# Shorter last-chunk tail, a feature-major merge turned by PE transposes, split x loads, PE warm-up matmuls and a new store hand-back

A Trainium2 kernel in raw Bass, reviewed for correctness before it was run.

## The reference

~~~python
import numpy as np
import jax
import jax.numpy as jnp
def _softmax(x, axis=-1):
    return jax.nn.softmax(x, axis=axis)
def _gelu(x):
    return jax.nn.gelu(x, approximate=True)
def _silu(x):
    return jax.nn.silu(x)
def _sigmoid(x):
    return jax.nn.sigmoid(x)
def _layernorm(x, axis=-1, eps=1e-05):
    m = jnp.mean(x, axis=axis, keepdims=True)
    v = jnp.var(x, axis=axis, keepdims=True)
    return (x - m) / jnp.sqrt(v + eps)
def _scatter_add(tgt, idx, src, axis=0):
    return tgt.at[idx].add(src)
def _segment_sum(src, seg, n):
    return jax.ops.segment_sum(src, seg, n)
kernel_name = 'mk_adj_resnorm_d1_adj_r2_9d6381'
def setup_inputs(seed: int=0):
    np.random.seed(seed)
    _w = jnp.asarray
    def _rec_inputs():
        import jax
        import jax.numpy as jnp
        _gk = jax.random.key(seed)
        x = -0.0005207 + 1.001 * jax.random.normal(jax.random.fold_in(_gk, 1), (4096, 128), jnp.float32)
        _w = (1.0 + jnp.arange(4096, dtype=jnp.float32)) ** (-0.5)
        _w = _w / _w.mean()
        _pij = jnp.clip(0.000488281 * _w[:, None] * _w[None, :], 0.0, 1.0)
        _a = jax.random.uniform(jax.random.fold_in(_gk, 2), (4096, 4096)) < _pij
        _a = jnp.logical_or(_a, jnp.eye(4096, dtype=bool))
        _af = _a.astype(jnp.float32)
        _af = _af * jax.random.uniform(jax.random.fold_in(_gk, 3), (4096, 4096), jnp.float32, 0.05, 1)
        adj = _af
        return (x, adj)
    x, adj = _rec_inputs()
    def _L0_gnn_setup():
        import jax, jax.numpy as jnp
        import numpy as np
        N = 4096
        D = 128
        L = 3
        def _cxin_conv(x, a, eps, W, b):
            ax = a @ x
            h = ax + (1.0 + eps[0]) * ax
            for i in range(L):
                h = jax.nn.relu(h @ W[i].T + b[i])
            return h
        key = jax.random.key(seed)
        ks = jax.random.split(key, 8)
        s = 1.0 / np.sqrt(D)
        return {'x1': jax.random.normal(ks[0], (N, D), jnp.float32), 'x2': jax.random.normal(ks[1], (N, D), jnp.float32), 'G1': jax.random.uniform(ks[2], (N, N), jnp.float32), 'G2': jax.random.uniform(ks[3], (N, N), jnp.float32), 'eps1': jnp.zeros((1,), jnp.float32), 'eps2': jnp.zeros((1,), jnp.float32), 'W1': jax.random.normal(ks[4], (L, D, D), jnp.float32) * s, 'b1': jnp.zeros((L, D), jnp.float32), 'W2': jax.random.normal(ks[5], (L, D, D), jnp.float32) * s, 'b2': jnp.zeros((L, D), jnp.float32), 'Wm': jax.random.normal(ks[6], (D, 2 * D), jnp.float32) * (1.0 / np.sqrt(2 * D)), 'bm': jnp.zeros((D,), jnp.float32)}
    _L0_gnn_all = _L0_gnn_setup()
    _L0_gnn_in = {k: v for k, v in _L0_gnn_all.items() if k in ('x2', 'eps1', 'eps2', 'W1', 'b1', 'W2', 'b2', 'Wm', 'bm')}
    del _L0_gnn_all
    return {'x': x, 'adj': adj, 'L0_gnn_x2': _L0_gnn_in['x2'], 'L0_gnn_eps1': _L0_gnn_in['eps1'], 'L0_gnn_eps2': _L0_gnn_in['eps2'], 'L0_gnn_W1': _L0_gnn_in['W1'], 'L0_gnn_b1': _L0_gnn_in['b1'], 'L0_gnn_W2': _L0_gnn_in['W2'], 'L0_gnn_b2': _L0_gnn_in['b2'], 'L0_gnn_Wm': _L0_gnn_in['Wm'], 'L0_gnn_bm': _L0_gnn_in['bm']}
def reference(x, adj, L0_gnn_x2, L0_gnn_eps1, L0_gnn_eps2, L0_gnn_W1, L0_gnn_b1, L0_gnn_W2, L0_gnn_b2, L0_gnn_Wm, L0_gnn_bm):
    import jax
    import jax.numpy as jnp
    def _L0_gnn_ref(x1, x2, G1, G2, eps1, eps2, W1, b1, W2, b2, Wm, bm):
        import jax, jax.numpy as jnp
        import numpy as np
        N = 4096
        D = 128
        L = 3
        def _cxin_conv(x, a, eps, W, b):
            ax = a @ x
            h = ax + (1.0 + eps[0]) * ax
            for i in range(L):
                h = jax.nn.relu(h @ W[i].T + b[i])
            return h
        out1 = _cxin_conv(x1, G1, eps1, W1, b1)
        out2 = _cxin_conv(x2, G2, eps2, W2, b2)
        merged = jnp.concatenate((out1, out2), axis=1)
        return merged @ Wm.T + bm
    x = _layernorm(x + _L0_gnn_ref(x, L0_gnn_x2, adj, adj, L0_gnn_eps1, L0_gnn_eps2, L0_gnn_W1, L0_gnn_b1, L0_gnn_W2, L0_gnn_b2, L0_gnn_Wm, L0_gnn_bm), axis=-1)
    return x
_drawn_inputs = setup_inputs
def setup_inputs(seed=0):
    import zlib
    import numpy as np
    out = dict(_drawn_inputs(seed))
    spreads = {'L0_gnn_b1': (0.0, 0.1), 'L0_gnn_b2': (0.0, 0.1), 'L0_gnn_bm': (0.0, 0.1)}
    factors = {}
    for name, (base, spread) in spreads.items():
        noise = np.random.default_rng([zlib.crc32(name.encode()), seed]).standard_normal(out[name].shape)
        drawn = base * np.exp(spread * noise) if base else spread * noise
        out[name] = jnp.asarray(drawn.astype(out[name].dtype))
    for name, factor in factors.items():
        out[name] = (out[name] * factor).astype(out[name].dtype)
    return out
~~~

## The kernel before

This version passed the check below.

~~~python
from contextlib import ExitStack
import concourse.bass as bass
from concourse import mybir
ALU = mybir.AluOpType
ACT = mybir.ActivationFunctionType
F32 = mybir.dt.float32
F32R = mybir.dt.float32r
P = 128
N = 4096
D = 128
LAYERS = 3
T = N // P
COLS = 512
CHUNKS = N // COLS
TILES = COLS // P
GSLOTS = 2
GROUPS = T // GSLOTS
GCOLS = GSLOTS * COLS
RING = 8
LOADS = 4
LAG = 3
STEPS = GROUPS + LAG
XSLOTS = 4
XPIECES = T // XSLOTS
XCOLS = XSLOTS * D
XPG = XSLOTS // GSLOTS
EPS = 1e-5
NW = 2 * LAYERS + 2
def build(nc, x1, x2, adj, wts, bias, eps, bm, out):
    with ExitStack() as ctx:
        def sb(name, shape, dt=F32):
            return ctx.enter_context(nc.sbuf_tensor(name, shape, dt))
        def pb(name, shape):
            return ctx.enter_context(nc.psum_tensor(name, shape, F32))
        def sem(name):
            return ctx.enter_context(nc.semaphore(name))
        x1_sb = sb("x1_sb", [P, T * D])
        x2_in = sb("x2_in", [P, 2, XCOLS])
        x_hi = sb("x_hi", [P, 2, T * D], F32R)
        x_lo = sb("x_lo", [P, 2, T * D], F32R)
        a_in = sb("a_in", [P, LOADS, GCOLS])
        a_hi = sb("a_hi", [P, RING, GCOLS], F32R)
        a_lo = sb("a_lo", [P, RING, GCOLS], F32R)
        w_in = sb("w_in", [P, NW, D])
        w_hi = sb("w_hi", [P, NW, D], F32R)
        w_lo = sb("w_lo", [P, NW, D], F32R)
        bias_sb = sb("bias_sb", [P, 2 * LAYERS])
        eps_sb = sb("eps_sb", [P, 2])
        gain = sb("gain", [P, 2])
        bm_sb = sb("bm_sb", [P, D])
        ln_eps = sb("ln_eps", [P, 1])
        h = sb("h", [P, 2, COLS])
        h_hi = sb("h_hi", [P, 2, COLS], F32R)
        h_lo = sb("h_lo", [P, 2, COLS], F32R)
        y = sb("y", [P, COLS])
        stats = sb("stats", [P, TILES, 6])
        mv = sb("mv", [P, TILES, 2])
        std = sb("std", [P, TILES])
        rstd = sb("rstd", [P, TILES])
        normed = sb("normed", [P, COLS])
        acc = [pb(f"acc{b}", [P, COLS]) for b in range(2)]
        mlp = [pb(f"mlp{b}", [P, COLS]) for b in range(2)]
        merged = pb("merged", [P, COLS])
        a_loaded = [sem(f"a_loaded{s}") for s in range(LOADS)]
        x_loaded = [sem(f"x_loaded{s}") for s in range(2)]
        w_loaded = sem("w_loaded")
        small_loaded = sem("small_loaded")
        bm_loaded = sem("bm_loaded")
        a_hi_ready = sem("a_hi_ready")
        a_lo_ready = sem("a_lo_ready")
        group_used = sem("group_used")
        x_hi_ready = sem("x_hi_ready")
        x_lo_ready = sem("x_lo_ready")
        w_hi_ready = sem("w_hi_ready")
        w_lo_ready = sem("w_lo_ready")
        gain_ready = sem("gain_ready")
        ln_eps_ready = sem("ln_eps_ready")
        residual_ready = sem("residual_ready")
        acc1_done = sem("acc1_done")
        layer_done = [sem(f"layer_done{b}") for b in range(2)]
        h_ready = [sem(f"h_ready{b}") for b in range(2)]
        h_hi_ready = [sem(f"h_hi_ready{b}") for b in range(2)]
        h_lo_ready = [sem(f"h_lo_ready{b}") for b in range(2)]
        merge_done = sem("merge_done")
        y_ready = sem("y_ready")
        stats_ready = sem("stats_ready")
        var_ready = sem("var_ready")
        std_ready = sem("std_ready")
        rstd_ready = sem("rstd_ready")
        norm_ready = sem("norm_ready")
        stored = sem("stored")
        adj_rows = adj.rearrange("c g p n -> (c g p) n")
        x1_pieces = x1.rearrange("(p j t) d -> j p (t d)", p=P, j=XPIECES)
        x2_pieces = x2.rearrange("(p j t) d -> j p (t d)", p=P, j=XPIECES)
        out_chunks = out.rearrange("(p c t) d -> p c (t d)", p=P, c=CHUNKS)
        block = ctx.enter_context(nc.Block())
        @block.sync
        def _(sp):
            def load_group(c, g):
                if isinstance(c, int) and c == 0:
                    if g >= LOADS:
                        sp.wait_ge(a_lo_ready, g - LOADS + 1)
                else:
                    sp.wait_ge(a_lo_ready, c * GROUPS + (g - LOADS + 1))
                sp.dma_start(a_in[:, g % LOADS, :],
                             adj_rows[bass.ds((c * GROUPS + g) * P, P), :]).then_inc(a_loaded[g % LOADS], 16)
            def load_x(j):
                if j >= 2:
                    sp.wait_ge(x_lo_ready, 2 * (j - 1))
                sp.dma_start(x1_sb[:, j * XCOLS:(j + 1) * XCOLS], x1_pieces[j]).then_inc(x_loaded[j % 2], 16)
                sp.dma_start(x2_in[:, j % 2, :], x2_pieces[j]).then_inc(x_loaded[j % 2], 16)
            load_x(0)
            load_group(0, 0)
            load_group(0, 1)
            load_x(1)
            for g in range(2, GROUPS):
                load_group(0, g)
                if g % XPG == 1 and g // XPG + 1 < XPIECES:
                    load_x(g // XPG + 1)
                if g == 5:
                    sp.dma_start(w_in[:, :, :], wts).then_inc(w_loaded, 16)
            with sp.Fori(1, CHUNKS) as c:
                for g in range(GROUPS):
                    load_group(c, g)
        @block.gpsimd
        def _(pool):
            nc.gpsimd.memset(ln_eps[:, :], EPS).then_inc(ln_eps_ready, 1)
            pool.dma_start(bias_sb[:, :], bias).then_inc(small_loaded, 16)
            pool.dma_start(eps_sb[:, :], eps.to_broadcast([P, 2])).then_inc(small_loaded, 16)
            pool.dma_start(bm_sb[:, :], bm.to_broadcast([P, D])).then_inc(bm_loaded, 16)
            pool.wait_ge(bm_loaded, 16)
            pool.wait_ge(x_hi_ready, 2 * XPIECES)
            pool.wait_ge(x_lo_ready, 2 * XPIECES)
            for t in range(T):
                nc.gpsimd.tensor_tensor(x1_sb[:, t * D:(t + 1) * D], x1_sb[:, t * D:(t + 1) * D], bm_sb[:, :],
                                        ALU.add).then_inc(residual_ready, 1)
            with pool.Fori(0, CHUNKS) as m:
                pool.wait_ge(norm_ready, (m + 1) * TILES)
                pool.dma_start(out_chunks[:, bass.ds(m, 1), :], normed[:, :]).then_inc(stored, 16)
            pool.wait_ge(stored, 16 * CHUNKS)
        @block.tensor
        def _(pe):
            def accumulate(b, c, g):
                if b == 0:
                    pe.wait_ge(a_lo_ready, c * GROUPS + g + 1)
                if isinstance(c, int) and c == 0:
                    if g % XPG == 0:
                        pe.wait_ge(x_lo_ready, 2 * (g // XPG) + b + 1)
                elif g == 0:
                    pe.wait_ge(h_ready[b], (c - 1) * (LAYERS + 1) + 1)
                s = g % RING
                for u in range(GSLOTS):
                    t = g * GSLOTS + u
                    wh = x_hi[:, b, t * D:(t + 1) * D]
                    wl = x_lo[:, b, t * D:(t + 1) * D]
                    ah = a_hi[:, s, u * COLS:(u + 1) * COLS]
                    al = a_lo[:, s, u * COLS:(u + 1) * COLS]
                    nc.tensor.matmul(acc[b][:, :], wh, ah, start=(t == 0), stop=False)
                    nc.tensor.matmul(acc[b][:, :], wh, al, start=False, stop=False)
                    last = nc.tensor.matmul(acc[b][:, :], wl, ah, start=False, stop=(t == T - 1))
                return last
            def layer(b, m, l):
                pe.wait_ge(w_lo_ready, 1)
                pe.wait_ge(h_lo_ready[b], m * (LAYERS + 1) + l + 1)
                k = b * LAYERS + l
                nc.tensor.matmul(mlp[b][:, :], w_hi[:, k, :], h_hi[:, b, :], start=True, stop=False)
                nc.tensor.matmul(mlp[b][:, :], w_hi[:, k, :], h_lo[:, b, :], start=False, stop=False)
                nc.tensor.matmul(mlp[b][:, :], w_lo[:, k, :], h_hi[:, b, :], start=False,
                                 stop=True).then_inc(layer_done[b], 1)
            def merge(m):
                for b in range(2):
                    pe.wait_ge(h_lo_ready[b], (m + 1) * (LAYERS + 1))
                for j in range(TILES):
                    o = merged[:, j * D:(j + 1) * D]
                    for b in range(2):
                        k = 2 * LAYERS + b
                        hh = h_hi[:, b, j * P:(j + 1) * P]
                        hl = h_lo[:, b, j * P:(j + 1) * P]
                        nc.tensor.matmul(o, hh, w_hi[:, k, :], start=(b == 0), stop=False)
                        nc.tensor.matmul(o, hh, w_lo[:, k, :], start=False, stop=False)
                        last = nc.tensor.matmul(o, hl, w_hi[:, k, :], start=False, stop=(b == 1))
                last.then_inc(merge_done, 1)
            def mlp_step(m, s):
                if 3 <= s < 3 + 2 * LAYERS:
                    layer((s - 3) % 2, m, (s - 3) // 2)
                if s == 10:
                    merge(m)
            def chunk(c, m):
                for s in range(STEPS):
                    if s < GROUPS:
                        last = accumulate(0, c, s)
                        if s == GROUPS - 1:
                            last.then_inc(acc1_done, 1)
                    if s >= LAG:
                        accumulate(1, c, s - LAG).then_inc(group_used, 1)
                    if m is not None:
                        mlp_step(m, s)
            chunk(0, None)
            with pe.Fori(1, CHUNKS) as c:
                chunk(c, c - 1)
            for s in range(STEPS):
                mlp_step(CHUNKS - 1, s)
        @block.scalar
        def _(act):
            def x_high(j, b):
                if b == 0:
                    act.wait_ge(x_loaded[j % 2], 32 * (j // 2 + 1))
                src = x1_sb[:, j * XCOLS:(j + 1) * XCOLS] if b == 0 else x2_in[:, j % 2, :]
                nc.scalar.copy(x_hi[:, b, j * XCOLS:(j + 1) * XCOLS], src).then_inc(x_hi_ready, 1)
            def a_high(c, g):
                s = g % RING
                act.wait_ge(a_loaded[g % LOADS], c * (16 * GROUPS // LOADS) + 16 * (g // LOADS + 1))
                if not (isinstance(c, int) and c == 0 and g < RING):
                    act.wait_ge(group_used, c * GROUPS + (g - RING + 1))
                nc.scalar.copy(a_hi[:, s, :], a_in[:, g % LOADS, :]).then_inc(a_hi_ready, 1)
            def take_acc(b, m):
                if b == 0:
                    act.wait_ge(acc1_done, m + 1)
                else:
                    act.wait_ge(group_used, (m + 1) * GROUPS)
                nc.scalar.activation(h[:, b, :], acc[b][:, :], ACT.Copy,
                                     scale=gain[:, b:b + 1]).then_inc(h_ready[b], 1)
            def take_layer(b, m, l):
                act.wait_ge(layer_done[b], m * LAYERS + l + 1)
                k = b * LAYERS + l
                nc.scalar.activation(h[:, b, :], mlp[b][:, :], ACT.Relu,
                                     bias=bias_sb[:, k:k + 1]).then_inc(h_ready[b], 1)
            def deviation(m):
                act.wait_ge(var_ready, (m + 1) * TILES)
                nc.scalar.activation(std[:, :], mv[:, :, 1], ACT.Sqrt, bias=ln_eps[:, 0:1]).then_inc(std_ready, 1)
            def mlp_step(m, g):
                if g == 1:
                    take_acc(0, m)
                if g == 4:
                    take_acc(1, m)
                if 6 <= g < 6 + 2 * LAYERS:
                    take_layer((g - 6) % 2, m, (g - 6) // 2)
                if g == 14:
                    deviation(m)
            for g in range(GROUPS):
                if g % XPG == 0:
                    x_high(g // XPG, 0)
                a_high(0, g)
                if g % XPG == 0:
                    x_high(g // XPG, 1)
                if g == 8:
                    act.wait_ge(w_loaded, 16)
                    nc.scalar.copy(w_hi[:, :, :], w_in[:, :, :]).then_inc(w_hi_ready, 1)
            act.wait_ge(ln_eps_ready, 1)
            act.wait_ge(gain_ready, 1)
            with act.Fori(1, CHUNKS) as c:
                for g in range(GROUPS):
                    a_high(c, g)
                    mlp_step(c - 1, g)
            for g in range(GROUPS):
                mlp_step(CHUNKS - 1, g)
        @block.vector
        def _(dve):
            def x_low(j, b):
                dve.wait_ge(x_hi_ready, 2 * j + b + 1)
                cols = slice(j * XCOLS, (j + 1) * XCOLS)
                src = x1_sb[:, cols] if b == 0 else x2_in[:, j % 2, :]
                nc.vector.tensor_tensor(x_lo[:, b, cols], src, x_hi[:, b, cols].bitcast(F32),
                                        ALU.subtract).then_inc(x_lo_ready, 1)
            def a_low(c, g):
                s = g % RING
                dve.wait_ge(a_hi_ready, c * GROUPS + g + 1)
                nc.vector.tensor_tensor(a_lo[:, s, :], a_in[:, g % LOADS, :], a_hi[:, s, :].bitcast(F32),
                                        ALU.subtract).then_inc(a_lo_ready, 1)
            def split_h(b, m, n):
                count = m * (LAYERS + 1) + n + 1
                dve.wait_ge(h_ready[b], count)
                nc.vector.tensor_copy(h_hi[:, b, :], h[:, b, :]).then_inc(h_hi_ready[b], 1)
                dve.wait_ge(h_hi_ready[b], count)
                nc.vector.tensor_tensor(h_lo[:, b, :], h[:, b, :], h_hi[:, b, :].bitcast(F32),
                                        ALU.subtract).then_inc(h_lo_ready[b], 1)
            def statistics(m):
                dve.wait_ge(merge_done, m + 1)
                nc.vector.tensor_tensor(y[:, :], merged[:, :], x1_sb[:, bass.ds(m * COLS, COLS)],
                                        ALU.add).then_inc(y_ready, 1)
                dve.wait_ge(y_ready, m + 1)
                for j in range(TILES):
                    nc.vector.bn_stats(stats[:, j, :], y[:, j * D:(j + 1) * D]).then_inc(stats_ready, 1)
                dve.wait_ge(stats_ready, (m + 1) * TILES)
            def variances(m):
                for j in range(TILES):
                    nc.vector.bn_aggr(mv[:, j, :], stats[:, j, :]).then_inc(var_ready, 1)
            def normalise(m):
                dve.wait_ge(std_ready, m + 1)
                nc.vector.reciprocal(rstd[:, :], std[:, :]).then_inc(rstd_ready, 1)
                dve.wait_ge(rstd_ready, m + 1)
                dve.wait_ge(stored, m * 16)
                for j in range(TILES):
                    nc.vector.tensor_scalar(normed[:, j * D:(j + 1) * D], y[:, j * D:(j + 1) * D],
                                            mv[:, j, 0:1], rstd[:, j:j + 1], ALU.subtract,
                                            ALU.mult).then_inc(norm_ready, 1)
            def mlp_step(m, g):
                if g == 1:
                    split_h(0, m, 0)
                if g == 4:
                    split_h(1, m, 0)
                if 6 <= g < 6 + 2 * LAYERS:
                    split_h((g - 6) % 2, m, (g - 6) // 2 + 1)
                if g == 13:
                    statistics(m)
                if g == 14:
                    variances(m)
                if g == 15:
                    normalise(m)
            for g in range(GROUPS):
                if g % XPG == 0:
                    x_low(g // XPG, 0)
                a_low(0, g)
                if g % XPG == 0:
                    x_low(g // XPG, 1)
                if g == 6:
                    dve.wait_ge(small_loaded, 32)
                    nc.vector.tensor_scalar(gain[:, :], eps_sb[:, :], 1.0, 1.0, ALU.add,
                                            ALU.add).then_inc(gain_ready, 1)
                if g == 9:
                    dve.wait_ge(w_hi_ready, 1)
                    nc.vector.tensor_tensor(w_lo[:, :, :], w_in[:, :, :], w_hi[:, :, :].bitcast(F32),
                                            ALU.subtract).then_inc(w_lo_ready, 1)
            dve.wait_ge(residual_ready, T)
            with dve.Fori(1, CHUNKS) as c:
                for g in range(GROUPS):
                    a_low(c, g)
                    mlp_step(c - 1, g)
            for g in range(GROUPS):
                mlp_step(CHUNKS - 1, g)
def kernel(x, adj, L0_gnn_x2, L0_gnn_eps1, L0_gnn_eps2, L0_gnn_W1, L0_gnn_b1, L0_gnn_W2, L0_gnn_b2,
           L0_gnn_Wm, L0_gnn_bm):
    import numpy as np
    import concourse.bacc as bacc
    from concourse.bass_utils import run_bass_kernel_spmd
    f = np.ascontiguousarray
    a = np.asarray(adj).reshape(P, CHUNKS, TILES, P, GROUPS, GSLOTS)
    a = f(a.transpose(1, 4, 3, 5, 2, 0)).reshape(CHUNKS, GROUPS, P, GCOLS)
    w1, w2, wm = np.asarray(L0_gnn_W1), np.asarray(L0_gnn_W2), np.asarray(L0_gnn_Wm)
    w = f(np.concatenate([w1, w2, wm.reshape(D, 2, D).transpose(1, 0, 2)]).transpose(2, 0, 1))
    b = f(np.concatenate([np.asarray(L0_gnn_b1), np.asarray(L0_gnn_b2)]).T)
    e = np.concatenate([np.asarray(L0_gnn_eps1), np.asarray(L0_gnn_eps2)]).reshape(1, 2)
    arrays = {"x1": f(x), "x2": f(L0_gnn_x2), "adj_t": a, "wts": w, "bias": b, "eps": f(e),
              "bm": f(L0_gnn_bm).reshape(1, D)}
    nc = bacc.Bacc("TRN2", target_bir_lowering=False, num_devices=1)
    ins = [nc.dram_tensor(k, v.shape, mybir.dt.from_np(v.dtype), kind="ExternalInput").ap()
           for k, v in arrays.items()]
    out = nc.dram_tensor("out", (N, D), F32, kind="ExternalOutput").ap()
    build(nc, *ins, out)
    r = run_bass_kernel_spmd(nc, [arrays], core_ids=[0])
    return r.results[0]["out"]
~~~

## The change

The change aims to shorten the start and the tail of the fused graph-conv, MLP and layernorm kernel. The two x streams load and split alternately, and twelve zero matmuls keep the PE busy while the first data arrives. The merge now runs feature-major with 512-column matmuls, takes `bm` as a per-partition bias on ScalarE, and is turned back by four PE transposes, which removes the GpSimd residual pass. The last chunk is peeled on PE so that branch 0's MLP starts before branch 1's aggregation ends, and `normed_free` hands the output buffer back to VectorE.

~~~diff
--- before.py
+++ after.py
@@ -18,9 +18,11 @@
 GCOLS = GSLOTS * COLS
 RING = 8
 LOADS = 4
 LAG = 3
-STEPS = GROUPS + LAG
+LAST_LAG = 4
+WARM = 12
+TAIL = ((0, 0), (0, 1), (1, 0), (0, 2), (1, 1), (0, 3), (1, 2), (1, 3))
 XSLOTS = 4
 XPIECES = T // XSLOTS
 XCOLS = XSLOTS * D
 XPG = XSLOTS // GSLOTS
@@ -46,13 +48,16 @@
         w_lo = sb("w_lo", [P, NW, D], F32R)
         bias_sb = sb("bias_sb", [P, 2 * LAYERS])
         eps_sb = sb("eps_sb", [P, 2])
         gain = sb("gain", [P, 2])
-        bm_sb = sb("bm_sb", [P, D])
+        bm_sb = sb("bm_sb", [P, 1])
+        ident = sb("ident", [P, P])
         ln_eps = sb("ln_eps", [P, 1])
+        zeros = sb("zeros", [P, COLS], F32R)
         h = sb("h", [P, 2, COLS])
         h_hi = sb("h_hi", [P, 2, COLS], F32R)
         h_lo = sb("h_lo", [P, 2, COLS], F32R)
+        merged_sb = sb("merged_sb", [P, COLS])
         y = sb("y", [P, COLS])
         stats = sb("stats", [P, TILES, 6])
         mv = sb("mv", [P, TILES, 2])
         std = sb("std", [P, TILES])
@@ -60,13 +65,14 @@
         normed = sb("normed", [P, COLS])
         acc = [pb(f"acc{b}", [P, COLS]) for b in range(2)]
         mlp = [pb(f"mlp{b}", [P, COLS]) for b in range(2)]
         merged = pb("merged", [P, COLS])
+        turned = pb("turned", [P, COLS])
+        idle = pb("idle", [P, COLS])
         a_loaded = [sem(f"a_loaded{s}") for s in range(LOADS)]
-        x_loaded = [sem(f"x_loaded{s}") for s in range(2)]
+        x_loaded = [[sem(f"x{b + 1}_loaded{s}") for s in range(2)] for b in range(2)]
         w_loaded = sem("w_loaded")
         small_loaded = sem("small_loaded")
-        bm_loaded = sem("bm_loaded")
         a_hi_ready = sem("a_hi_ready")
         a_lo_ready = sem("a_lo_ready")
         group_used = sem("group_used")
         x_hi_ready = sem("x_hi_ready")
@@ -74,22 +80,27 @@
         w_hi_ready = sem("w_hi_ready")
         w_lo_ready = sem("w_lo_ready")
         gain_ready = sem("gain_ready")
         ln_eps_ready = sem("ln_eps_ready")
-        residual_ready = sem("residual_ready")
+        ident_zero = sem("ident_zero")
+        ident_ready = sem("ident_ready")
+        idle_ready = sem("idle_ready")
         acc1_done = sem("acc1_done")
         layer_done = [sem(f"layer_done{b}") for b in range(2)]
         h_ready = [sem(f"h_ready{b}") for b in range(2)]
         h_hi_ready = [sem(f"h_hi_ready{b}") for b in range(2)]
         h_lo_ready = [sem(f"h_lo_ready{b}") for b in range(2)]
         merge_done = sem("merge_done")
+        merged_ready = sem("merged_ready")
+        turn_done = sem("turn_done")
         y_ready = sem("y_ready")
         stats_ready = sem("stats_ready")
         var_ready = sem("var_ready")
         std_ready = sem("std_ready")
         rstd_ready = sem("rstd_ready")
         norm_ready = sem("norm_ready")
         stored = sem("stored")
+        normed_free = sem("normed_free")
         adj_rows = adj.rearrange("c g p n -> (c g p) n")
         x1_pieces = x1.rearrange("(p j t) d -> j p (t d)", p=P, j=XPIECES)
         x2_pieces = x2.rearrange("(p j t) d -> j p (t d)", p=P, j=XPIECES)
         out_chunks = out.rearrange("(p c t) d -> p c (t d)", p=P, c=CHUNKS)
@@ -103,47 +114,48 @@
                 else:
                     sp.wait_ge(a_lo_ready, c * GROUPS + (g - LOADS + 1))
                 sp.dma_start(a_in[:, g % LOADS, :],
                              adj_rows[bass.ds((c * GROUPS + g) * P, P), :]).then_inc(a_loaded[g % LOADS], 16)
-            def load_x(j):
+            def load_x(j, b):
                 if j >= 2:
-                    sp.wait_ge(x_lo_ready, 2 * (j - 1))
-                sp.dma_start(x1_sb[:, j * XCOLS:(j + 1) * XCOLS], x1_pieces[j]).then_inc(x_loaded[j % 2], 16)
-                sp.dma_start(x2_in[:, j % 2, :], x2_pieces[j]).then_inc(x_loaded[j % 2], 16)
-            load_x(0)
-            load_group(0, 0)
-            load_group(0, 1)
-            load_x(1)
-            for g in range(2, GROUPS):
+                    sp.wait_ge(x_lo_ready, 2 * (j - 2) + b + 1)
+                dst = x1_sb[:, j * XCOLS:(j + 1) * XCOLS] if b == 0 else x2_in[:, j % 2, :]
+                sp.dma_start(dst, (x1_pieces, x2_pieces)[b][j]).then_inc(x_loaded[b][j % 2], 16)
+            load_x(0, 0)
+            for g in range(GROUPS):
                 load_group(0, g)
-                if g % XPG == 1 and g // XPG + 1 < XPIECES:
-                    load_x(g // XPG + 1)
+                if g % XPG == 1:
+                    load_x(g // XPG, 1)
+                    if g // XPG + 1 < XPIECES:
+                        load_x(g // XPG + 1, 0)
                 if g == 5:
                     sp.dma_start(w_in[:, :, :], wts).then_inc(w_loaded, 16)
             with sp.Fori(1, CHUNKS) as c:
                 for g in range(GROUPS):
                     load_group(c, g)
         @block.gpsimd
         def _(pool):
-            nc.gpsimd.memset(ln_eps[:, :], EPS).then_inc(ln_eps_ready, 1)
             pool.dma_start(bias_sb[:, :], bias).then_inc(small_loaded, 16)
             pool.dma_start(eps_sb[:, :], eps.to_broadcast([P, 2])).then_inc(small_loaded, 16)
-            pool.dma_start(bm_sb[:, :], bm.to_broadcast([P, D])).then_inc(bm_loaded, 16)
-            pool.wait_ge(bm_loaded, 16)
-            pool.wait_ge(x_hi_ready, 2 * XPIECES)
-            pool.wait_ge(x_lo_ready, 2 * XPIECES)
-            for t in range(T):
-                nc.gpsimd.tensor_tensor(x1_sb[:, t * D:(t + 1) * D], x1_sb[:, t * D:(t + 1) * D], bm_sb[:, :],
-                                        ALU.add).then_inc(residual_ready, 1)
+            pool.dma_start(bm_sb[:, :], bm).then_inc(small_loaded, 16)
+            nc.gpsimd.memset(ln_eps[:, :], EPS).then_inc(ln_eps_ready, 1)
+            nc.gpsimd.memset(ident[:, :], 0.0).then_inc(ident_zero, 1)
+            pool.wait_ge(ident_zero, 1)
+            nc.gpsimd.affine_select(out=ident[:, :], in_=ident[:, :], compare_op=ALU.not_equal, fill=1.0,
+                                    base=0, pattern=[[-1, P]], channel_multiplier=1).then_inc(ident_ready, 1)
+            pool.sem_inc(normed_free, 1)
             with pool.Fori(0, CHUNKS) as m:
                 pool.wait_ge(norm_ready, (m + 1) * TILES)
                 pool.dma_start(out_chunks[:, bass.ds(m, 1), :], normed[:, :]).then_inc(stored, 16)
-            pool.wait_ge(stored, 16 * CHUNKS)
+                pool.wait_ge(stored, (m + 1) * 16)
+                pool.sem_inc(normed_free, 1)
         @block.tensor
         def _(pe):
             def accumulate(b, c, g):
-                if b == 0:
-                    pe.wait_ge(a_lo_ready, c * GROUPS + g + 1)
+                if b == 0 and isinstance(c, int) and c == 0:
+                    pe.wait_ge(a_lo_ready, g + 1)
+                elif b == 0 and g % 2 == 0:
+                    pe.wait_ge(a_lo_ready, c * GROUPS + g + 2)
                 if isinstance(c, int) and c == 0:
                     if g % XPG == 0:
                         pe.wait_ge(x_lo_ready, 2 * (g // XPG) + b + 1)
                 elif g == 0:
@@ -158,54 +170,66 @@
                     nc.tensor.matmul(acc[b][:, :], wh, ah, start=(t == 0), stop=False)
                     nc.tensor.matmul(acc[b][:, :], wh, al, start=False, stop=False)
                     last = nc.tensor.matmul(acc[b][:, :], wl, ah, start=False, stop=(t == T - 1))
                 return last
+            def weigh(bank, k, b, start, stop):
+                nc.tensor.matmul(bank[:, :], w_hi[:, k, :], h_hi[:, b, :], start=start, stop=False)
+                nc.tensor.matmul(bank[:, :], w_hi[:, k, :], h_lo[:, b, :], start=False, stop=False)
+                return nc.tensor.matmul(bank[:, :], w_lo[:, k, :], h_hi[:, b, :], start=False, stop=stop)
             def layer(b, m, l):
-                pe.wait_ge(w_lo_ready, 1)
                 pe.wait_ge(h_lo_ready[b], m * (LAYERS + 1) + l + 1)
-                k = b * LAYERS + l
-                nc.tensor.matmul(mlp[b][:, :], w_hi[:, k, :], h_hi[:, b, :], start=True, stop=False)
-                nc.tensor.matmul(mlp[b][:, :], w_hi[:, k, :], h_lo[:, b, :], start=False, stop=False)
-                nc.tensor.matmul(mlp[b][:, :], w_lo[:, k, :], h_hi[:, b, :], start=False,
-                                 stop=True).then_inc(layer_done[b], 1)
-            def merge(m):
-                for b in range(2):
-                    pe.wait_ge(h_lo_ready[b], (m + 1) * (LAYERS + 1))
+                weigh(mlp[b], b * LAYERS + l, b, True, True).then_inc(layer_done[b], 1)
+            def merge(b, m):
+                pe.wait_ge(h_lo_ready[b], (m + 1) * (LAYERS + 1))
+                last = weigh(merged, 2 * LAYERS + b, b, b == 0, b == 1)
+                if b == 1:
+                    last.then_inc(merge_done, 1)
+            def turn(m):
+                pe.wait_ge(merged_ready, m + 1)
                 for j in range(TILES):
-                    o = merged[:, j * D:(j + 1) * D]
-                    for b in range(2):
-                        k = 2 * LAYERS + b
-                        hh = h_hi[:, b, j * P:(j + 1) * P]
-                        hl = h_lo[:, b, j * P:(j + 1) * P]
-                        nc.tensor.matmul(o, hh, w_hi[:, k, :], start=(b == 0), stop=False)
-                        nc.tensor.matmul(o, hh, w_lo[:, k, :], start=False, stop=False)
-                        last = nc.tensor.matmul(o, hl, w_hi[:, k, :], start=False, stop=(b == 1))
-                last.then_inc(merge_done, 1)
+                    last = nc.tensor.transpose(turned[:, j * D:(j + 1) * D],
+                                               merged_sb[:, j * P:(j + 1) * P], ident[:, :])
+                last.then_inc(turn_done, 1)
             def mlp_step(m, s):
-                if 3 <= s < 3 + 2 * LAYERS:
-                    layer((s - 3) % 2, m, (s - 3) // 2)
-                if s == 10:
-                    merge(m)
-            def chunk(c, m):
-                for s in range(STEPS):
+                if 2 <= s < 2 + 2 * LAYERS:
+                    layer((s - 2) % 2, m, (s - 2) // 2)
+                if s == 9:
+                    merge(0, m)
+                    merge(1, m)
+                if s == 11:
+                    turn(m)
+            def chunk(c, m, lag, tail):
+                for s in range(GROUPS + lag):
                     if s < GROUPS:
                         last = accumulate(0, c, s)
                         if s == GROUPS - 1:
                             last.then_inc(acc1_done, 1)
-                    if s >= LAG:
-                        accumulate(1, c, s - LAG).then_inc(group_used, 1)
+                    if s >= lag:
+                        accumulate(1, c, s - lag).then_inc(group_used, 1)
                     if m is not None:
                         mlp_step(m, s)
-            chunk(0, None)
-            with pe.Fori(1, CHUNKS) as c:
-                chunk(c, c - 1)
-            for s in range(STEPS):
-                mlp_step(CHUNKS - 1, s)
+                    if tail and s == GROUPS + lag - 2:
+                        layer(0, c, 0)
+            pe.wait_ge(idle_ready, 1)
+            for _ in range(WARM):
+                nc.tensor.matmul(idle[:, :], zeros[:, 0:P], zeros[:, :], start=True, stop=True)
+            chunk(0, None, LAG, False)
+            pe.wait_ge(w_lo_ready, 1)
+            pe.wait_ge(ident_ready, 1)
+            with pe.Fori(1, CHUNKS - 1) as c:
+                chunk(c, c - 1, LAG, False)
+            last_chunk = CHUNKS - 1
+            chunk(last_chunk, last_chunk - 1, LAST_LAG, True)
+            for b, l in ((0, 1), (1, 0), (0, 2), (1, 1)):
+                layer(b, last_chunk, l)
+            merge(0, last_chunk)
+            layer(1, last_chunk, 2)
+            merge(1, last_chunk)
+            turn(last_chunk)
         @block.scalar
         def _(act):
             def x_high(j, b):
-                if b == 0:
-                    act.wait_ge(x_loaded[j % 2], 32 * (j // 2 + 1))
+                act.wait_ge(x_loaded[b][j % 2], 16 * (j // 2 + 1))
                 src = x1_sb[:, j * XCOLS:(j + 1) * XCOLS] if b == 0 else x2_in[:, j % 2, :]
                 nc.scalar.copy(x_hi[:, b, j * XCOLS:(j + 1) * XCOLS], src).then_inc(x_hi_ready, 1)
             def a_high(c, g):
                 s = g % RING
@@ -227,22 +251,28 @@
                                      bias=bias_sb[:, k:k + 1]).then_inc(h_ready[b], 1)
             def deviation(m):
                 act.wait_ge(var_ready, (m + 1) * TILES)
                 nc.scalar.activation(std[:, :], mv[:, :, 1], ACT.Sqrt, bias=ln_eps[:, 0:1]).then_inc(std_ready, 1)
+            def take_merged(m):
+                act.wait_ge(merge_done, m + 1)
+                nc.scalar.activation(merged_sb[:, :], merged[:, :], ACT.Identity,
+                                     bias=bm_sb[:, 0:1]).then_inc(merged_ready, 1)
             def mlp_step(m, g):
                 if g == 1:
                     take_acc(0, m)
-                if g == 4:
+                if g == 3:
                     take_acc(1, m)
-                if 6 <= g < 6 + 2 * LAYERS:
-                    take_layer((g - 6) % 2, m, (g - 6) // 2)
+                if 4 <= g < 4 + 2 * LAYERS:
+                    take_layer((g - 4) % 2, m, (g - 4) // 2)
+                if g == 11:
+                    take_merged(m)
                 if g == 14:
                     deviation(m)
             for g in range(GROUPS):
                 if g % XPG == 0:
                     x_high(g // XPG, 0)
                 a_high(0, g)
-                if g % XPG == 0:
+                if g % XPG == 1:
                     x_high(g // XPG, 1)
                 if g == 8:
                     act.wait_ge(w_loaded, 16)
                     nc.scalar.copy(w_hi[:, :, :], w_in[:, :, :]).then_inc(w_hi_ready, 1)
@@ -251,10 +281,16 @@
             with act.Fori(1, CHUNKS) as c:
                 for g in range(GROUPS):
                     a_high(c, g)
                     mlp_step(c - 1, g)
-            for g in range(GROUPS):
-                mlp_step(CHUNKS - 1, g)
+            last_chunk = CHUNKS - 1
+            for b, n in TAIL:
+                if n == 0:
+                    take_acc(b, last_chunk)
+                else:
+                    take_layer(b, last_chunk, n - 1)
+            take_merged(last_chunk)
+            deviation(last_chunk)
         @block.vector
         def _(dve):
             def x_low(j, b):
                 dve.wait_ge(x_hi_ready, 2 * j + b + 1)
@@ -274,10 +310,10 @@
                 dve.wait_ge(h_hi_ready[b], count)
                 nc.vector.tensor_tensor(h_lo[:, b, :], h[:, b, :], h_hi[:, b, :].bitcast(F32),
                                         ALU.subtract).then_inc(h_lo_ready[b], 1)
             def statistics(m):
-                dve.wait_ge(merge_done, m + 1)
-                nc.vector.tensor_tensor(y[:, :], merged[:, :], x1_sb[:, bass.ds(m * COLS, COLS)],
+                dve.wait_ge(turn_done, m + 1)
+                nc.vector.tensor_tensor(y[:, :], turned[:, :], x1_sb[:, bass.ds(m * COLS, COLS)],
                                         ALU.add).then_inc(y_ready, 1)
                 dve.wait_ge(y_ready, m + 1)
                 for j in range(TILES):
                     nc.vector.bn_stats(stats[:, j, :], y[:, j * D:(j + 1) * D]).then_inc(stats_ready, 1)
@@ -288,47 +324,51 @@
             def normalise(m):
                 dve.wait_ge(std_ready, m + 1)
                 nc.vector.reciprocal(rstd[:, :], std[:, :]).then_inc(rstd_ready, 1)
                 dve.wait_ge(rstd_ready, m + 1)
-                dve.wait_ge(stored, m * 16)
+                dve.wait_ge(normed_free, m + 1)
                 for j in range(TILES):
                     nc.vector.tensor_scalar(normed[:, j * D:(j + 1) * D], y[:, j * D:(j + 1) * D],
                                             mv[:, j, 0:1], rstd[:, j:j + 1], ALU.subtract,
                                             ALU.mult).then_inc(norm_ready, 1)
             def mlp_step(m, g):
                 if g == 1:
                     split_h(0, m, 0)
-                if g == 4:
+                if g == 3:
                     split_h(1, m, 0)
-                if 6 <= g < 6 + 2 * LAYERS:
-                    split_h((g - 6) % 2, m, (g - 6) // 2 + 1)
+                if 4 <= g < 4 + 2 * LAYERS:
+                    split_h((g - 4) % 2, m, (g - 4) // 2 + 1)
                 if g == 13:
                     statistics(m)
                 if g == 14:
                     variances(m)
                 if g == 15:
                     normalise(m)
+            nc.vector.memset(zeros[:, :].bitcast(F32), 0.0).then_inc(idle_ready, 1)
             for g in range(GROUPS):
                 if g % XPG == 0:
                     x_low(g // XPG, 0)
                 a_low(0, g)
-                if g % XPG == 0:
+                if g % XPG == 1:
                     x_low(g // XPG, 1)
                 if g == 6:
-                    dve.wait_ge(small_loaded, 32)
+                    dve.wait_ge(small_loaded, 48)
                     nc.vector.tensor_scalar(gain[:, :], eps_sb[:, :], 1.0, 1.0, ALU.add,
                                             ALU.add).then_inc(gain_ready, 1)
                 if g == 9:
                     dve.wait_ge(w_hi_ready, 1)
                     nc.vector.tensor_tensor(w_lo[:, :, :], w_in[:, :, :], w_hi[:, :, :].bitcast(F32),
                                             ALU.subtract).then_inc(w_lo_ready, 1)
-            dve.wait_ge(residual_ready, T)
             with dve.Fori(1, CHUNKS) as c:
                 for g in range(GROUPS):
                     a_low(c, g)
                     mlp_step(c - 1, g)
-            for g in range(GROUPS):
-                mlp_step(CHUNKS - 1, g)
+            last_chunk = CHUNKS - 1
+            for b, n in TAIL:
+                split_h(b, last_chunk, n)
+            statistics(last_chunk)
+            variances(last_chunk)
+            normalise(last_chunk)
 def kernel(x, adj, L0_gnn_x2, L0_gnn_eps1, L0_gnn_eps2, L0_gnn_W1, L0_gnn_b1, L0_gnn_W2, L0_gnn_b2,
            L0_gnn_Wm, L0_gnn_bm):
     import numpy as np
     import concourse.bacc as bacc
@@ -340,9 +380,9 @@
     w = f(np.concatenate([w1, w2, wm.reshape(D, 2, D).transpose(1, 0, 2)]).transpose(2, 0, 1))
     b = f(np.concatenate([np.asarray(L0_gnn_b1), np.asarray(L0_gnn_b2)]).T)
     e = np.concatenate([np.asarray(L0_gnn_eps1), np.asarray(L0_gnn_eps2)]).reshape(1, 2)
     arrays = {"x1": f(x), "x2": f(L0_gnn_x2), "adj_t": a, "wts": w, "bias": b, "eps": f(e),
-              "bm": f(L0_gnn_bm).reshape(1, D)}
+              "bm": f(L0_gnn_bm).reshape(D, 1)}
     nc = bacc.Bacc("TRN2", target_bir_lowering=False, num_devices=1)
     ins = [nc.dram_tensor(k, v.shape, mybir.dt.from_np(v.dtype), kind="ExternalInput").ap()
            for k, v in arrays.items()]
     out = nc.dram_tensor("out", (N, D), F32, kind="ExternalOutput").ap()
~~~

## The check

The check is the build for the chip, then a run in the instruction-level simulator with its race detector on. The run must end, and the outputs must be finite and agree with the reference within bounds. The ways it can end:

A. it passes
B. a data race: two accesses to the same memory (SBUF, PSUM or DRAM) that nothing orders, a PSUM bank conflict among them
C. a semaphore race: a wait that different increments can meet, or an increment or clear that is not ordered with a wait and can change what the wait sees
D. deadlock or hang: instructions wait on each other for ever, whether the build finds the cycle, the simulator stops, or the run times out
E. NaN or inf turns up in an output or on the way
F. wrong values: finite, but they differ from the reference by more than the check allows
G. a read of memory that was never written or still holds another tile's data, or an access out of bounds
H. the build refuses the kernel: no space, an operand or instruction that the hardware rules do not allow, or a check of the builder such as low-precision accumulation
I. the chip stops the program with an error

## The review, before the run

**Loop deadlock (c = 1..6).** This is the largest risk, because PE now waits one group ahead: `pe.wait_ge(a_lo_ready, c * GROUPS + g + 2)`.
- Group g+1 needs `group_used` >= 16c+g-6. PE has already posted 16c+g-3, or 16c+g-4 with `LAST_LAG`.
- PE runs layers at s=2..7; ACT takes them and DVE splits them at g=4..9.
- PE s=4 needs `a_low(c,5)`. That sits behind DVE's g=4 split, which needs ACT g=4, which needs the PE layer at s=2.
- PE s=6 and s=8 follow the same pattern, each resting on the layer two steps earlier.
- Merge at s=9 needs the g=8 and g=9 splits.
- `take_merged` at g=11 needs s=9, `turn` at s=11 needs g=11, and `statistics` at g=13 needs s=11.
- PE s=10 needs `a_high(c,11)`, which ACT issues before `take_merged`. No cycle exists.

**Peeled tail.**
- At s=18 `layer(0, c, 0)` waits for `h_lo_ready[0]` >= 29. That is the first `TAIL` split, fed by `acc1_done` = 8 at s=15.
- `take_acc(1,7)` needs `group_used` = 128, posted at s=19.
- The remaining PE order is (0,1),(1,0),(0,2),(1,1), merge 0, (1,2), merge 1. Every wait is met by an earlier `TAIL` entry.

**x loads.**
- `x_lo_ready` rises in order 2j+b+1 on DVE, so `2 * (j - 2) + b + 1` names the reader of the slot being reloaded.
- Each `x_loaded[b][j % 2]` has one DMA in flight.
- SP at g=5 waits for 3, and `x1` piece 1 was issued at g=1.

**PSUM.** Seven tensors of one 2 KiB bank each fit in eight.
- `merged`: PE has already waited on `merged_ready` in `turn(m)` before it writes merge m+1.
- `turned`: `turn(m+1)` waits for `take_merged(m+1)`. ACT issues that after `deviation(m)`, which waited on `var_ready`, hence after DVE read the bank.
- The merge opens with `start` only for b=0 and closes at b=1. The layer between them in the tail uses `mlp[1]`.
- Four transposes in one bank accumulate nothing.

**SBUF reuse.**
- `merged_sb` is rewritten only after `merge_done` m+2, later in PE order than `turn(m)`.
- `h`, `h_hi` and `h_lo`: the next `take_acc` follows s=15 or later, past the merge at s=9.
- `normed`: 1+m increments of `normed_free` against a wait of m+1, and the m-th follows the wait on `stored`.
- Total SBUF use is about 197 KiB per partition, inside the roughly 208 KiB the Trainium skill's SBUF page gives.

**Constants.**
- `small_loaded` is 3×16 and the only wait is 48. ACT reaches `bias_sb` and `bm_sb` through `gain_ready`.
- `ident` is waited for before the first `turn`, and its zeroing is fenced by `ident_zero`.
- `w_lo_ready` is waited for once, before any layer.
- `x1_sb` is no longer modified, so dropping `residual_ready` is sound.

**Layout and numerics.**
- `w_hi[:, k, :]` as stationary gives [dout, col], so `bm` per partition is right.
- Each transposed 128-column tile returns to [node, feature], matching `x1_sb` and the row order p·32+4c+t.
- The three-product split is kept, and the transpose is fp32 into fp32 PSUM.

**Least trusted place.** `nc.vector.memset(zeros[:, :].bitcast(F32), 0.0)` feeds float32r matmuls. Every other float32r operand is written through a float32r output. A verifier that demands rounded producers could refuse this one, although zero is exact in either format. `pool.sem_inc` is also new to this kernel and could fail as a builder call.

A 0.69, B 0.03, C 0.03, D 0.02, E 0.01, F 0.02, G 0.01, H 0.18, I 0.01

Forecast: A

## The result

The version passed the check.

## Why

The build accepted the kernel, and the run ended with no race reported and values within bounds. The reasons below are read from the code; no run with a part left out is shown.

**Look-ahead wait on PE.** In the steady loop PE waits on even groups for `c * GROUPS + g + 2`, which covers groups g and g+1.
- Ring: `a_high` for group g+1 needs `group_used` of 16c+g-6. Before that wait is met, PE has posted at least 16c+g-3, or 16c+g-4 in the last chunk. By this count the largest lag is now 6. A `LAST_LAG` of 7 would stop at g=8, with 16c+1 posted against 16c+2 needed (not run).
- MLP: DVE runs `mlp_step(c - 1, g)` before `a_low(c, g + 1)`, so PE's wait at s also rests on the MLP steps up to g=s.
  - PE at s=4, 6 and 8 rests on the layers issued at s=2, 4 and 6.
  - At s=12, `a_high(c, 13)` sits behind `take_merged` at g=11, which needs the merge at s=9.
  - At s=14, `a_low(c, 15)` sits behind `statistics` and `variances`, which need `turn` at s=11.
- A slip: start the layers at s=4 and leave the splits at g=4. On PE the wait for group 5 comes before the layer. On DVE the split comes before `a_low(c, 5)`. PE would wait for DVE, and DVE, through ACT, for the layer behind PE's wait (not run).

**Peeled tail.** PE issues `layer(0, c, 0)` at s=18, after `acc1_done` at s=15. `take_acc(1, 7)` needs `group_used` of 128, posted at s=19. ACT and DVE share the `TAIL` order, and each later PE layer or merge needs only entries whose inputs PE has already issued.

**x loads.** DVE raises `x_lo_ready` in the order (0,0), (0,1), (1,0), so `2 * (j - 2) + b + 1` names the split of the piece two before. Each `x_loaded[b][j % 2]` then has one DMA outstanding, and `16 * (j // 2 + 1)` can be met only by the intended one.

**Merge and turn.** Merge m+1 comes after PE's `merged_ready` wait in `turn(m)`. `take_merged(m + 1)` needs a merge that follows `turn(m)` on PE, so `merged_sb` is free. ACT reaches it after `deviation(m)`, whose `var_ready` wait follows DVE's read of `turned`. Without the `merged_ready` wait, the transposes could read `merged_sb` early (not run).

**Layout.** With the weights stationary the merge gives [feature, node], so `bm` is a per-partition bias. Column j·128+p is node p·32+4m+j, so transposed tile j lines up with `x1_sb[:, bass.ds(m * COLS, COLS)]`.

**Output buffer.** `normalise(m)` waits for m+1. GpSimd gives one increment up front and one after each completed store. Without the first, DVE's wait would come before its `norm_ready` increments, and GpSimd's `norm_ready` wait before its loop increment, so each would wait for the other (not run). The wait inside the last trip also covers the final store.

**Builder.** The pass settles that the bitcast `memset` of the float32r tile, `affine_select` and `sem_inc` are accepted here.

The evidence does not settle the numerical margin, the time saved, or whether the twelve warm-up matmuls help.

## On a chip

The pass does not show whether the warm-up pays: the Trainium skill's TensorE page says the clock is released by a free-running activity window of about 3.4 µs of sustained work, which only a timed chip run can test. The exact values of the float32r products and of ScalarE's `Sqrt` on silicon also stay open; the skill's ScalarE page calls the budget for `Sqrt` loose, and nothing shown measures either for this kernel.

## The review in hindsight

The forecast was right. The step that decided it was the loop trace: it set the new one-group-ahead wait against both `group_used` and the DVE order, and found the waits at s=4, 6 and 8 each resting on a layer issued two steps earlier. The tail trace and the bank, `normed_free` and x-load counts then covered most of the other changes.

One gap is real. "No cycle exists" is stated after the waits at s=4, 6, 8 and 10; those at s=12 and s=14 are not worked through. They rest on `take_merged`, `statistics`, `variances` and `deviation`, the chain that now runs through `turn`. The review lists most of those links but never joins them to PE's last two waits. Those waits are met, through the merge at s=9 and the turn at s=11.

The least trusted place, the `memset` through a bitcast into a float32r tile, was a fair doubt about a builder rule that reading the kernel could not decide. The build accepted it.

## What to carry to other kernels

When a wait is widened to cover several items at once, recount both the ring depth and the program order of every engine that must produce the extra item, since a lag or step offset that was safe before may now close a cycle. When a last trip is peeled out of a loop, write down each engine's order side by side and check that every wait is met by something earlier. When one semaphore is split or replaced by a hand-back count, check the first wait, the last trip and how many increments can be in flight.
